# Gated cross-attention followed by a gated top-2 mixture-of-experts feed-forward

A Trainium2 kernel in raw Bass, and a series of changes to it. Each change is traced through the code, then its result is given.

The first half runs 1024 tokens as four groups of two 128-token tiles through normalisation, cross-attention, residual, a second normalisation and routing. GpSimd then scatters each token's fp16 high and low parts, target and gate into per-expert regions of `rows_dram`, and SP adds padding rows behind each expert's rows. In the second half 23 expert tiles pass through two slots: SP loads `in_rows`, the tensor engine transposes and multiplies, ScalarE applies the GELU, VectorE evacuates PSUM and scales by the gate, and GpSimd scatters `y_sb` to `results_dram`. Counting semaphores order the engines, most of them raised once per group or once per tile, and DMA semaphores rise by 16 per transfer. At the end the two results of each token are loaded and added to `x1`.

## The inputs

The reference program's inputs, by name, type and shape:

~~~text
x: float32 [16, 64, 128]
ctx_1024: float32 [16, 64, 128]
g_xattn: float32 [1]
g_ffn: float32 [1]
L0_xattn_Wk: float32 [128, 128]
L0_xattn_Wv: float32 [128, 128]
L0_xattn_bv: float32 [128]
L0_xattn_Wq: float32 [128, 128]
L0_xattn_bq: float32 [128]
L0_xattn_Wo: float32 [128, 128]
L0_xattn_bo: float32 [128]
L0_ffn_gate_w: float32 [8, 128]
L0_ffn_w1: float32 [512, 8, 128]
L0_ffn_b1: float32 [8, 512]
L0_ffn_w2: float32 [128, 8, 512]
L0_ffn_b2: float32 [8, 128]
~~~

## The kernel

This version passes the check below.

~~~python
from contextlib import ExitStack
import concourse.bass as bass
from concourse import mybir
ALU = mybir.AluOpType
ACT = mybir.ActivationFunctionType
AX_X = mybir.AxisListType.X
F32, F16, BF16 = mybir.dt.float32, mybir.dt.float16, mybir.dt.bfloat16
I32, U32 = mybir.dt.int32, mybir.dt.uint32
P = 128
BATCH, SEQ = 16, 64
TOKENS = BATCH * SEQ
TILES = TOKENS // P
GROUP = 2
GROUPS = TILES // GROUP
EXPERTS, TOP_K, FF = 8, 2, 512
BLOCKS = FF // P
SLOTS = TOP_K * TOKENS
REGION = TOKENS + P
PAD_ROW = EXPERTS * REGION
N_TILES = (SLOTS - EXPERTS) // P + EXPERTS
ROW = P + 2
TARGET, GATE = P, P + 1
NO_TARGET = 4 * SLOTS
EPS = 1e-5
WSCALE = 16.0
SCORE_SCALE = float(P) ** -0.5
WQ, WK, WV, WOT, GATEW, BQ, BV, BO, GX, GF = 0, P, 2 * P, 3 * P, 4 * P, 4 * P + 8, 4 * P + 9, 4 * P + 10, 5 * P + 10, 5 * P + 11
WCOLS = 5 * P + 12
def gated_block(nc, x, ctx_t, wpack, biases, w1, w2, out):
    ctx = ExitStack()
    with ctx:
        def sb(name, shape, dt):
            return ctx.enter_context(nc.sbuf_tensor(name, shape, dt))
        def sem(name):
            return ctx.enter_context(nc.semaphore(name))
        rows_dram = nc.dram_tensor("dispatched", [PAD_ROW + P, ROW], I32, kind="Internal").ap()
        results_dram = nc.dram_tensor("results", [SLOTS, P], F32, kind="Internal").ap()
        ident = sb("ident", [P, P], F32)
        ident16 = sb("ident16", [P, P], F16)
        before = sb("before", [P, P], BF16)
        ones = sb("ones", [P, P], BF16)
        ones_col = sb("ones_col", [P, 1], F32)
        iota_i = sb("iota_i", [P, EXPERTS], I32)
        iota_e = sb("iota_e", [P, EXPERTS], F32)
        region_i = sb("region_i", [P, EXPERTS], I32)
        region = sb("region", [P, EXPERTS], F32)
        target = sb("target", [P, TILES, TOP_K], I32)
        pad_rows = sb("pad_rows", [P, ROW], I32)
        minus_half = sb("minus_half", [P, TILES], F32)
        block_sel = sb("block_sel", [P, BLOCKS, P], F16)
        out_sel = sb("out_sel", [P, P], F16)
        tile_i = sb("tile_i", [1, N_TILES, EXPERTS], I32)
        tile_no = sb("tile_no", [1, N_TILES, EXPERTS], F32)
        edge_i = sb("edge_i", [1, EXPERTS, TILES], I32)
        edge = sb("edge", [1, EXPERTS, TILES], F32)
        upto = sb("upto", [1, EXPERTS, EXPERTS], F32)
        x_sb = sb("x_sb", [P, TILES, P], F32)
        ctx_sb = sb("ctx_sb", [P, TOKENS], F32)
        wp = sb("wp", [P, WCOLS], F32)
        bias_in = sb("bias_in", [64, EXPERTS * P], F32)
        w1_sb = sb("w1_sb", [P, EXPERTS, FF], F32)
        w2_sb = sb("w2_sb", [P, EXPERTS, FF], F32)
        w1_hi = sb("w1_hi", [P, EXPERTS, FF], F16)
        w1_lo = sb("w1_lo", [P, EXPERTS, FF], F16)
        w2_hi = sb("w2_hi", [P, EXPERTS, FF], F16)
        w2_lo = sb("w2_lo", [P, EXPERTS, FF], F16)
        bias16 = sb("bias16", [P, EXPERTS, P], F16)
        bias_hi = sb("bias_hi", [64, EXPERTS * P], F16)
        fused = sb("fused", [P, 3 * P + 1], F32)
        tanhs = sb("tanhs", [P, 2], F32)
        out_bias = sb("out_bias", [P, P], F32)
        x_bias = sb("x_bias", [P, TILES, P], F32)
        stats = sb("stats", [P, TILES, 6], F32)
        meanvar = sb("meanvar", [P, TILES, 2], F32)
        var_eps = sb("var_eps", [P, TILES], F32)
        rstd = sb("rstd", [P, TILES], F32)
        xn = sb("xn", [P, TILES, P], F32)
        xn_t = sb("xn_t", [P, GROUPS, GROUP * P], F32)
        q_t = sb("q_t", [P, GROUPS, GROUP * P], F32)
        v_sb = sb("v_sb", [P, GROUPS, GROUP * P], F32)
        s_max = sb("s_max", [P, GROUPS, GROUP], F32)
        s_sub = sb("s_sub", [P, GROUPS, GROUP, SEQ], F32)
        probs = sb("probs", [P, TILES, P], F32)
        p_t = sb("p_t", [P, GROUPS, GROUP * P], F32)
        rden = sb("rden", [P, GROUPS, GROUP], F32)
        rgate = sb("rgate", [P, GROUPS, GROUP], F32)
        x1 = sb("x1", [P, TILES, P], F32)
        stats2 = sb("stats2", [P, TILES, 6], F32)
        meanvar2 = sb("meanvar2", [P, TILES, 2], F32)
        var_eps2 = sb("var_eps2", [P, TILES], F32)
        rstd2 = sb("rstd2", [P, TILES], F32)
        xn2 = sb("xn2", [P, TILES, P], F32)
        xn2_t = sb("xn2_t", [P, GROUPS, GROUP * P], F32)
        logits = sb("logits", [P, TILES, EXPERTS], F32)
        sorted_l = sb("sorted_l", [P, TILES, EXPERTS], F32)
        index = sb("index", [P, TILES, EXPERTS], U32)
        index_f = sb("index_f", [P, TILES, TOP_K], F32)
        choice = sb("choice", [P, TILES, TOP_K, EXPERTS], F32)
        chosen = sb("chosen", [P, TILES, EXPERTS], BF16)
        shifted = sb("shifted", [P, TILES, EXPERTS], F32)
        exps = sb("exps", [P, TILES, EXPERTS], F32)
        exp_sum = sb("exp_sum", [P, TILES], F32)
        exp_rec = sb("exp_rec", [P, TILES], F32)
        gates = sb("gates", [P, TILES, TOP_K], F32)
        place = sb("place", [P, TILES, EXPERTS], F32)
        place_k = sb("place_k", [P, TILES, TOP_K, EXPERTS], F32)
        slot_f = sb("slot_f", [P, TILES, TOP_K], F32)
        slot = sb("slot", [P, TOP_K * TILES], U32)
        rows = sb("rows", [P, TILES, TOP_K, ROW], I32)
        counts = sb("counts", [1, EXPERTS], F32)
        over = sb("over", [1, EXPERTS, TILES], F32)
        n_tiles = sb("n_tiles", [1, EXPERTS], F32)
        upto_n = sb("upto_n", [1, EXPERTS, EXPERTS], F32)
        ends = sb("ends", [1, EXPERTS], F32)
        past = sb("past", [1, N_TILES, EXPERTS], F32)
        past_n = sb("past_n", [1, N_TILES, EXPERTS], F32)
        tile_e = sb("tile_e", [1, N_TILES], F32)
        tile_base = sb("tile_base", [1, N_TILES], F32)
        tile_row = sb("tile_row", [1, N_TILES], F32)
        tile_row2 = sb("tile_row2", [1, N_TILES], F32)
        tile_rows = sb("tile_rows", [1, N_TILES], I32)
        tile_experts = sb("tile_experts", [1, N_TILES], I32)
        fill_rows = sb("fill_rows", [1, EXPERTS], I32)
        in_rows = sb("in_rows", [P, 2, ROW], I32)
        xs_t = sb("xs_t", [P, 2, 2 * P], F16)
        hid = sb("hid", [P, 2, FF], F32)
        hid_hi = sb("hid_hi", [P, 2, FF], F16)
        hid_lo = sb("hid_lo", [P, 2, FF], F16)
        y_sb = sb("y_sb", [P, 2, P], F32)
        ahead = sb("ahead", [P, 2, 2], I32)
        aims = sb("aims", [P, 2, 2], I32)
        row_parts, in_parts = rows[:].bitcast(F16), in_rows[:].bitcast(F16)
        res = sb("res", [P, TOP_K, TILES, P], F32)
        out_sb = sb("out_sb", [P, TILES, P], F32)
        bank = [ctx.enter_context(nc.psum_tensor(f"bank{i}", [P, 512], F32)) for i in range(8)]
        small = [bank[0], bank[4]]
        turn = [bank[1], bank[5]]
        query = [bank[2], bank[6]]
        score = [bank[3], bank[7]]
        DEN, LOGIT, RANK, COUNT = 400, 408, 432, 456
        xs_ps = [bank[0], bank[4]]
        hid_ps = [bank[1], bank[5]]
        y_ps = [bank[2], bank[6]]
        ld_x, ld_ctx, ld_w = [sem(f"ld_x{i}") for i in range(2)], sem("ld_ctx"), sem("ld_w")
        ld_b, ld_w1, ld_w2 = sem("ld_b"), sem("ld_w1"), sem("ld_w2")
        pool_set, consts, dve_set = sem("pool_set"), sem("consts"), sem("dve_set")
        zeroed = sem("zeroed")
        fused_ps, fused_ok, tanh_ok = sem("fused_ps"), sem("fused_ok"), sem("tanh_ok")
        bias_ok, xbias_ok = sem("bias_ok"), sem("xbias_ok")
        dve = sem("dve")
        var_ok, rstd_ok, xn_ok = sem("var_ok"), sem("rstd_ok"), sem("xn_ok")
        v_ps, v_ok = sem("v_ps"), sem("v_ok")
        xnt_ps, xnt_ok, q_ps, q_ok = sem("xnt_ps"), sem("xnt_ok"), sem("q_ps"), sem("q_ok")
        s_ps, sub_ok, prob_ok = sem("s_ps"), sem("sub_ok"), sem("prob_ok")
        pt_ps, pt_ok, o_ps = sem("pt_ps"), sem("pt_ok"), sem("o_ps")
        var2_ok, rstd2_ok, xn2_ok = sem("var2_ok"), sem("rstd2_ok"), sem("xn2_ok")
        x2t_ps, x2t_ok, logit_ps = sem("x2t_ps"), sem("x2t_ok"), sem("logit_ps")
        chosen_ok, rank_ps, shift_ok, exps_ok = sem("chosen_ok"), sem("rank_ps"), sem("shift_ok"), sem("exps_ok")
        hi_ok, row_ok = sem("hi_ok"), sem("row_ok")
        group_done = sem("group_done")
        sent = sem("sent")
        padded, filled = sem("padded"), sem("filled")
        count_ps, table_ok = sem("count_ps"), sem("table_ok")
        w1hi_ok, w1_ok, w2hi_ok, w2_ok, bias16_ok = sem("w1hi_ok"), sem("w1_ok"), sem("w2hi_ok"), sem("w2_ok"), sem("bias16_ok")
        loaded = [sem(f"loaded{i}") for i in range(2)]
        xs_in_ps, xs_ok, hid_in_ps, hid_hi_ok, hid_ok, hid_lo_ok = sem("xs_in_ps"), sem("xs_ok"), sem("hid_in_ps"), sem("hid_hi_ok"), sem("hid_ok"), sem("hid_lo_ok")
        y_in_ps, y_ok, row_read, aim_ok = sem("y_in_ps"), sem("y_ok"), sem("row_read"), sem("aim_ok")
        may_scatter = sem("may_scatter")
        scattered = [sem(f"scattered{i}") for i in range(2)]
        ld_res, out_ok, stored = [sem(f"ld_res{i}") for i in range(4)], sem("out_ok"), sem("stored")
        x_view = x.rearrange("(t p) d -> p t d", p=P)
        out_view = out.rearrange("(t p) d -> p t d", p=P)
        res_view = results_dram.rearrange("(k t p) d -> p k t d", p=P, k=TOP_K)
        HALF = TILES // 2
        def experts_of(g):
            return slice(g * EXPERTS // GROUPS, (g + 1) * EXPERTS // GROUPS)
        def group(g):
            return slice(g * GROUP, (g + 1) * GROUP)
        block = ctx.enter_context(nc.Block())
        @block.sync
        def _(sp):
            for i in range(2):
                sp.dma_start(x_sb[:, i * HALF:(i + 1) * HALF, :], x_view[:, i * HALF:(i + 1) * HALF, :]).then_inc(ld_x[i], 16)
            sp.dma_start(ctx_sb[:], ctx_t).then_inc(ld_ctx, 16)
            sp.dma_start(w1_sb[:], w1).then_inc(ld_w1, 16)
            sp.wait_ge(zeroed, 1)
            for i in range(2):
                sp.dma_start(bias_in[32 * i:32 * i + BLOCKS + 1, :], biases).then_inc(ld_b, 16)
            sp.dma_start(w2_sb[:], w2).then_inc(ld_w2, 16)
            sp.wait_ge(consts, 1)
            sp.dma_start(rows_dram[PAD_ROW:PAD_ROW + P, :], pad_rows[:]).then_inc(padded, 16)
            sp.wait_ge(table_ok, 1)
            for e in range(EXPERTS):
                at = sp.value_load(fill_rows[0:1, e:e + 1], min_val=0, max_val=PAD_ROW - P)
                sp.dma_start(rows_dram[bass.ds(at, P), :], pad_rows[:]).then_inc(filled, 16)
            sp.wait_ge(sent, 16 * SLOTS // P)
            sp.wait_ge(filled, 16 * EXPERTS)
            sp.wait_ge(padded, 16)
            def load_rows(t, i, s):
                at = sp.value_load(tile_rows[0:1, bass.ds(t, 1)], min_val=0, max_val=PAD_ROW)
                if i is not None:
                    sp.wait_ge(row_read, t - 1)
                sp.dma_start(in_rows[:, s, :], rows_dram[bass.ds(at, P), :]).then_inc(loaded[s], 16)
            load_rows(0, None, 0)
            load_rows(1, None, 1)
            with sp.Fori(1, N_TILES // 2) as k:
                load_rows(2 * k, 0, 0)
                load_rows(2 * k + 1, 0, 1)
            load_rows(N_TILES - 1, 0, 0)
            sp.wait_ge(scattered[0], 16 * ((N_TILES + 1) // 2))
            sp.wait_ge(scattered[1], 16 * (N_TILES // 2))
            for i in range(4):
                q = slice(2 * i, 2 * i + 2)
                for k in range(TOP_K):
                    sp.dma_start(res[:, k, q, :], res_view[:, k, q, :]).then_inc(ld_res[i], 16)
            for i in range(4):
                q = slice(2 * i, 2 * i + 2)
                sp.wait_ge(out_ok, i + 1)
                sp.dma_start(out_view[:, q, :], out_sb[:, q, :]).then_inc(stored, 16)
            sp.wait_ge(stored, 64)
        def send(pool, g):
            pool.wait_ge(row_ok, g + 1)
            for t in range(g * GROUP, (g + 1) * GROUP):
                for k in range(TOP_K):
                    j = TOP_K * t + k
                    pool.indirect_dma_start(rows_dram, bass.IndirectOffsetOnAxis(ap=slot[:, j:j + 1], axis=0),
                                            rows[:, t, k, :], None).then_inc(sent, 16)
        @block.gpsimd
        def _(pool):
            n = 0
            for m in (ident, ident16, probs, block_sel, out_sel):
                pool.memset(m[:], 0.0).then_inc(pool_set, 1)
            pool.memset(pad_rows[:], 0).then_inc(pool_set, 1)
            pool.memset(before[:], 1.0).then_inc(pool_set, 1)
            pool.memset(upto[:], 1.0).then_inc(pool_set, 1)
            pool.memset(minus_half[:], -0.5).then_inc(pool_set, 1)
            pool.iota(iota_i[:], [[1, EXPERTS]], base=0, channel_multiplier=0).then_inc(pool_set, 1)
            pool.iota(region_i[:], [[REGION, EXPERTS]], base=0, channel_multiplier=0).then_inc(pool_set, 1)
            pool.iota(target[:], [[P, TILES], [TOKENS, TOP_K]], base=0, channel_multiplier=1).then_inc(pool_set, 1)
            pool.iota(tile_i[:], [[1, N_TILES], [0, EXPERTS]], base=0, channel_multiplier=0).then_inc(pool_set, 1)
            pool.iota(edge_i[:], [[0, EXPERTS], [P, TILES]], base=0, channel_multiplier=0).then_inc(pool_set, 1)
            pool.wait_ge(pool_set, 14)
            pool.affine_select(out=ident[:], in_=ident[:], compare_op=ALU.not_equal, fill=1.0, base=0,
                               pattern=[[-1, P]], channel_multiplier=1).then_inc(pool_set, 1)
            pool.affine_select(out=ident16[:], in_=ident16[:], compare_op=ALU.not_equal, fill=1.0, base=0,
                               pattern=[[-1, P]], channel_multiplier=1).then_inc(pool_set, 1)
            pool.affine_select(out=before[:], in_=before[:], compare_op=ALU.is_gt, fill=0.0, base=0,
                               pattern=[[1, P]], channel_multiplier=-1).then_inc(pool_set, 1)
            pool.affine_select(out=upto[:], in_=upto[:], compare_op=ALU.is_ge, fill=0.0, base=0,
                               pattern=[[1, EXPERTS], [-1, EXPERTS]], channel_multiplier=0).then_inc(pool_set, 1)
            pool.memset(pad_rows[:, TARGET:TARGET + 1], NO_TARGET).then_inc(pool_set, 1)
            for i in range(2):
                if i:
                    pool.wait_ge(pool_set, 21)
                pool.affine_select(out=block_sel[:], in_=block_sel[:], compare_op=ALU.not_equal, fill=1.0,
                                   base=-32 * i, pattern=[[-1, BLOCKS], [0, P]], channel_multiplier=1).then_inc(pool_set, 1)
                pool.affine_select(out=out_sel[:], in_=out_sel[:], compare_op=ALU.not_equal, fill=1.0,
                                   base=-32 * i - BLOCKS, pattern=[[0, P]], channel_multiplier=1).then_inc(pool_set, 1)
            pool.wait_ge(pool_set, 23)
            pool.memset(ones_col[:], 1.0).then_inc(consts, 1)
            for i in range(2):
                h = slice(i * HALF, (i + 1) * HALF)
                pool.wait_ge(var_ok, i + 1)
                pool.tensor_tensor(rstd[:, h], var_eps[:, h], minus_half[:, h], ALU.pow).then_inc(rstd_ok, 1)
            pool.wait_ge(bias_ok, 1)
            pool.tensor_tensor(x_bias[:], x_sb[:], out_bias[:, None, :].to_broadcast((P, TILES, P)), ALU.add).then_inc(xbias_ok, 1)
            for g in range(GROUPS):
                pool.wait_ge(var2_ok, g + 1)
                pool.tensor_tensor(rstd2[:, group(g)], var_eps2[:, group(g)], minus_half[:, group(g)], ALU.pow).then_inc(rstd2_ok, 1)
                if g:
                    send(pool, g - 1)
            send(pool, GROUPS - 1)
            limit = pool.to_reg(SLOTS - 1)
            def scatter(t, s):
                pool.wait_ge(y_ok, t + 1)
                pool.sem_inc(may_scatter, 1)
                pool.indirect_dma_start(results_dram, bass.IndirectOffsetOnAxis(ap=aims[:].bitcast(U32)[:, s, 0:1], axis=0),
                                        y_sb[:, s, :], None, bounds_check=limit,
                                        oob_is_err=False).then_inc(scattered[s], 16)
            with pool.Fori(0, N_TILES // 2) as k:
                scatter(2 * k, 0)
                scatter(2 * k + 1, 1)
            scatter(N_TILES - 1, 0)
        @block.scalar
        def _(act):
            act.dma_start(wp[:], wpack).then_inc(ld_w, 16)
            act.wait_ge(ld_w, 16)
            act.activation(tanhs[:], wp[:, GX:GF + 1], ACT.Tanh).then_inc(tanh_ok, 1)
            act.wait_ge(fused_ps, 1)
            act.activation(fused[:], small[0][:, 0:3 * P + 1], ACT.Copy).then_inc(fused_ok, 1)
            def copy_v(g):
                act.wait_ge(v_ps, g + 1)
                act.activation(v_sb[:, g, :], turn[g % 2][:, 0:GROUP * P], ACT.Copy).then_inc(v_ok, 1)
            def copy_xt(g):
                act.wait_ge(xnt_ps, g + 1)
                act.activation(xn_t[:, g, :], turn[g % 2][:, 0:GROUP * P], ACT.Copy).then_inc(xnt_ok, 1)
            def copy_q(g):
                act.wait_ge(q_ps, g + 1)
                act.activation(q_t[:, g, :], query[g % 2][:, 0:GROUP * P], ACT.Identity,
                               bias=fused[:, 2 * P:2 * P + 1]).then_inc(q_ok, 1)
            def exp_scores(g):
                act.wait_ge(sub_ok, g + 1)
                for h in range(2):
                    half = slice(h * SEQ, (h + 1) * SEQ)
                    act.activation(probs[half, group(g), half], s_sub[half, g, :, :], ACT.Exp,
                                   scale=SCORE_SCALE).then_inc(prob_ok, 1)
            def copy_pt(g):
                act.wait_ge(pt_ps, g + 1)
                act.activation(p_t[:, g, :], query[g % 2][:, 0:GROUP * P], ACT.Copy).then_inc(pt_ok, 1)
            def copy_x2t(g):
                act.wait_ge(x2t_ps, g + 1)
                act.activation(xn2_t[:, g, :], turn[g % 2][:, 0:GROUP * P], ACT.Copy).then_inc(x2t_ok, 1)
            def high_part(g):
                act.wait_ge(xn2_ok, g + 1)
                for k in range(TOP_K):
                    act.activation(row_parts[:, group(g), k, 0:P], xn2[:, group(g), :], ACT.Copy).then_inc(hi_ok, 1)
            def exp_logits(g):
                act.wait_ge(shift_ok, g + 1)
                act.activation(exps[:, group(g), :], shifted[:, group(g), :], ACT.Exp).then_inc(exps_ok, 1)
            for g in range(2):
                copy_v(g)
            act.wait_ge(consts, 1)
            for g in range(GROUPS):
                if g >= 2:
                    copy_v(g)
                copy_xt(g)
                copy_q(g)
                exp_scores(g)
                copy_pt(g)
                copy_x2t(g)
                high_part(g)
                exp_logits(g)
                q = experts_of(g)
                if g == 0:
                    act.wait_ge(ld_w1, 16)
                    act.wait_ge(ld_w2, 16)
                act.activation(w1_hi[:, q], w1_sb[:, q], ACT.Copy, scale=WSCALE).then_inc(w1hi_ok, 1)
                act.activation(w2_hi[:, q], w2_sb[:, q], ACT.Copy, scale=WSCALE).then_inc(w2hi_ok, 1)
            def gelu(t, s, first=False):
                act.wait_ge(hid_in_ps, t + 1)
                if not first:
                    act.wait_ge(y_in_ps, t - 1)
                act.activation(hid_hi[:, s, :], hid_ps[s][:, :], ACT.Gelu_apprx_tanh, scale=1.0 / WSCALE).then_inc(hid_hi_ok, 1)
                act.activation(hid[:, s, :], hid_ps[s][:, :], ACT.Gelu_apprx_tanh, scale=1.0 / WSCALE).then_inc(hid_ok, 1)
            gelu(0, 0, True)
            gelu(1, 1, True)
            with act.Fori(1, N_TILES // 2) as k:
                gelu(2 * k, 0)
                gelu(2 * k + 1, 1)
            gelu(N_TILES - 1, 0)
        @block.tensor
        def _(pe):
            pe.wait_ge(ld_w, 16)
            pe.wait_ge(dve_set, 1)
            ps = small[0]
            pe.matmul(ps[:, 0:P], wp[:, WQ:WQ + P], wp[:, WK:WK + P], start=True, stop=True)
            pe.matmul(ps[:, P:2 * P], wp[:, WV:WV + P], wp[:, WOT:WOT + P], start=True, stop=True)
            pe.matmul(ps[:, 2 * P:2 * P + 1], wp[:, WK:WK + P], wp[:, BQ:BQ + 1], start=True, stop=True)
            pe.matmul(ps[:, 2 * P + 1:3 * P + 1], out_bias[:], wp[:, WOT:WOT + P], start=True, stop=True).then_inc(fused_ps, 1)
            def values(g):
                if g == 0:
                    pe.wait_ge(fused_ok, 1)
                    pe.wait_ge(ld_ctx, 16)
                if g >= 2:
                    pe.wait_ge(x2t_ok, g - 1)
                for j in range(GROUP):
                    t = g * GROUP + j
                    mm = pe.matmul(turn[g % 2][:, j * P:(j + 1) * P], ctx_sb[:, t * P:(t + 1) * P], fused[:, P:2 * P],
                                   start=True, stop=True)
                mm.then_inc(v_ps, 1)
            def norm_t(g):
                if g == 0:
                    pe.wait_ge(consts, 1)
                pe.wait_ge(xn_ok, (g + 1) * GROUP)
                pe.wait_ge(v_ok, g + 1)
                for j in range(GROUP):
                    mm = pe.transpose(turn[g % 2][:, j * P:(j + 1) * P], xn[:, g * GROUP + j, :], ident[:])
                mm.then_inc(xnt_ps, 1)
            def queries(g):
                pe.wait_ge(xnt_ok, g + 1)
                if g >= 2:
                    pe.wait_ge(pt_ok, g - 1)
                pe.matmul(query[g % 2][:, 0:GROUP * P], fused[:, 0:P], xn_t[:, g, :], start=True, stop=True).then_inc(q_ps, 1)
            def scores(g):
                pe.wait_ge(q_ok, g + 1)
                if g >= 2:
                    pe.wait_ge(var2_ok, g - 1)
                for j in range(GROUP):
                    for h in range(2):
                        at = (g * GROUP + j) * P + h * SEQ
                        mm = pe.matmul(score[g % 2][h * SEQ:(h + 1) * SEQ, j * SEQ:(j + 1) * SEQ],
                                       q_t[:, g, j * P + h * SEQ:j * P + (h + 1) * SEQ], ctx_sb[:, at:at + SEQ],
                                       start=True, stop=True)
                mm.then_inc(s_ps, 1)
            def probs_t(g):
                pe.wait_ge(prob_ok, 2 * (g + 1))
                for j in range(GROUP):
                    mm = pe.transpose(query[g % 2][:, j * P:(j + 1) * P], probs[:, g * GROUP + j, :], ident[:])
                mm.then_inc(pt_ps, 1)
            def attend(g):
                pe.wait_ge(pt_ok, g + 1)
                if g >= 2:
                    pe.wait_ge(group_done, g - 1)
                for j in range(GROUP):
                    pe.matmul(small[g % 2][:, DEN + j:DEN + j + 1], p_t[:, g, j * P:(j + 1) * P], ones_col[:],
                              start=True, stop=True)
                for j in range(GROUP):
                    mm = pe.matmul(score[g % 2][:, j * P:(j + 1) * P], p_t[:, g, j * P:(j + 1) * P],
                                   v_sb[:, g, j * P:(j + 1) * P], start=True, stop=True)
                mm.then_inc(o_ps, 1)
            def norm2_t(g):
                pe.wait_ge(xn2_ok, g + 1)
                for j in range(GROUP):
                    mm = pe.transpose(turn[g % 2][:, j * P:(j + 1) * P], xn2[:, g * GROUP + j, :], ident[:])
                mm.then_inc(x2t_ps, 1)
            def route(g):
                pe.wait_ge(x2t_ok, g + 1)
                for j in range(GROUP):
                    at = LOGIT + j * EXPERTS
                    mm = pe.matmul(small[g % 2][:, at:at + EXPERTS], xn2_t[:, g, j * P:(j + 1) * P],
                                   wp[:, GATEW:GATEW + EXPERTS], start=True, stop=True)
                mm.then_inc(logit_ps, 1)
            def ranks(g):
                pe.wait_ge(chosen_ok, g + 1)
                for j in range(GROUP):
                    t = g * GROUP + j
                    at = RANK + j * EXPERTS
                    mm = pe.matmul(small[g % 2][:, at:at + EXPERTS], before[:], chosen[:, t, :], start=True, stop=t == 0)
                    for u in range(t):
                        mm = pe.matmul(small[g % 2][:, at:at + EXPERTS], ones[:], chosen[:, u, :], start=False, stop=u == t - 1)
                mm.then_inc(rank_ps, 1)
            for g in range(2):
                values(g)
            for g in range(GROUPS):
                if g >= 2:
                    values(g)
                norm_t(g)
                queries(g)
                scores(g)
                probs_t(g)
                attend(g)
                norm2_t(g)
                route(g)
                ranks(g)
            pe.wait_ge(group_done, GROUPS - 1)
            for t in range(TILES):
                mm = pe.matmul(small[0][0:1, COUNT:COUNT + EXPERTS], ones[:, 0:1], chosen[:, t, :],
                               start=t == 0, stop=t == TILES - 1)
            mm.then_inc(count_ps, 1)
            def expert_of(t):
                return pe.value_load(tile_experts[0:1, bass.ds(t, 1)], min_val=0, max_val=EXPERTS - 1)
            def turn_rows(t, s, n, first=False):
                pe.wait_ge(loaded[s], 16 * n)
                if not first:
                    pe.wait_ge(xs_ok, t - 1)
                to = xs_ps[s][:, :].bitcast(F16)
                pe.transpose(to[:, 0:P], in_parts[:, s, 0:P], ident16[:])
                pe.transpose(to[:, P:2 * P], in_parts[:, s, P:2 * P], ident16[:]).then_inc(xs_in_ps, 1)
            def may_hidden(t, first=False):
                pe.wait_ge(xs_ok, t + 1)
                if not first:
                    pe.wait_ge(hid_ok, t - 1)
            def hidden(e, s):
                hi, lo = xs_t[:, s, 0:P], xs_t[:, s, P:2 * P]
                pe.matmul(hid_ps[s][:, :], bias16[:, bass.ds(e, 1), :], block_sel[:], start=True, stop=False)
                for b in range(BLOCKS):
                    to = hid_ps[s][:, b * P:(b + 1) * P]
                    pe.matmul(to, w1_hi[:, bass.ds(e, 1), b * P:(b + 1) * P], hi, start=False, stop=False)
                    pe.matmul(to, w1_hi[:, bass.ds(e, 1), b * P:(b + 1) * P], lo, start=False, stop=False)
                    mm = pe.matmul(to, w1_lo[:, bass.ds(e, 1), b * P:(b + 1) * P], hi, start=False, stop=b == BLOCKS - 1)
                mm.then_inc(hid_in_ps, 1)
            def output(t, s, e, first=False):
                pe.wait_ge(hid_hi_ok, t + 1)
                if not first:
                    pe.wait_ge(y_ok, t - 1)
                to = y_ps[s][:, 0:P]
                pe.matmul(to, out_sel[:], bias16[:, bass.ds(e, 1), :], start=True, stop=False)
                for b in range(BLOCKS):
                    pe.matmul(to, hid_hi[:, s, b * P:(b + 1) * P], w2_hi[:, bass.ds(e, 1), b * P:(b + 1) * P], start=False, stop=False)
                    pe.matmul(to, hid_hi[:, s, b * P:(b + 1) * P], w2_lo[:, bass.ds(e, 1), b * P:(b + 1) * P], start=False, stop=False)
                pe.wait_ge(hid_lo_ok, t + 1)
                for b in range(BLOCKS):
                    mm = pe.matmul(to, hid_lo[:, s, b * P:(b + 1) * P], w2_hi[:, bass.ds(e, 1), b * P:(b + 1) * P], start=False, stop=b == BLOCKS - 1)
                mm.then_inc(y_in_ps, 1)
            pe.wait_ge(table_ok, 1)
            pe.wait_ge(w1_ok, GROUPS)
            pe.wait_ge(w2_ok, GROUPS)
            pe.wait_ge(bias16_ok, 1)
            def step(t, s, n, first=False):
                e, e_before = expert_of(t), expert_of(t - 1)
                may_hidden(t, first)
                turn_rows(t + 1, 1 - s, n)
                hidden(e, s)
                output(t - 1, 1 - s, e_before, first)
            turn_rows(0, 0, 1, True)
            e = expert_of(0)
            may_hidden(0, True)
            turn_rows(1, 1, 1, True)
            hidden(e, 0)
            step(1, 1, 2, True)
            e, e_before = expert_of(2), expert_of(1)
            may_hidden(2)
            turn_rows(3, 1, 2)
            hidden(e, 0)
            output(1, 1, e_before, True)
            with pe.Fori(1, N_TILES // 2 - 1) as k:
                step(2 * k + 1, 1, k + 2)
                step(2 * k + 2, 0, k + 2)
            last = N_TILES - 1
            step(last - 1, 1, last // 2 + 1)
            e, e_before = expert_of(last), expert_of(last - 1)
            may_hidden(last)
            hidden(e, 0)
            output(last - 1, 1, e_before)
            output(last, 0, e)
        @block.vector
        def _(v):
            done = 0
            def then(instruction):
                nonlocal done
                instruction.then_inc(dve, 1)
                done += 1
                return done
            v.memset(bias_in[:], 0.0).then_inc(zeroed, 1)
            v.memset(ones[:], 1.0)
            then(v.memset(bias16[:], 0.0))
            v.wait_ge(ld_w, 16)
            v.tensor_copy(out_bias[:], wp[:, BV:BV + 1].to_broadcast((P, P))).then_inc(dve_set, 1)
            for i in range(2):
                tiles = range(i * HALF, (i + 1) * HALF)
                v.wait_ge(ld_x[i], 16)
                for t in tiles:
                    n = then(v.bn_stats(stats[:, t, :], x_sb[:, t, :]))
                v.wait_ge(dve, n)
                for t in tiles:
                    n = then(v.bn_aggr(meanvar[:, t, :], stats[:, t, :]))
                v.wait_ge(dve, n)
                h = slice(i * HALF, (i + 1) * HALF)
                v.tensor_scalar(var_eps[:, h], meanvar[:, h, 1], EPS, None, ALU.add).then_inc(var_ok, 1)
            for t in range(TILES):
                v.wait_ge(rstd_ok, t // HALF + 1)
                v.tensor_scalar(xn[:, t, :], x_sb[:, t, :], meanvar[:, t, 0:1], rstd[:, t:t + 1],
                                ALU.subtract, ALU.mult).then_inc(xn_ok, 1)
            v.wait_ge(fused_ok, 1)
            n = then(v.tensor_tensor(out_bias[:], fused[:, 2 * P + 1:3 * P + 1], wp[:, BO:BO + P], ALU.add))
            v.wait_ge(dve, n)
            v.wait_ge(tanh_ok, 1)
            v.tensor_scalar(out_bias[:], out_bias[:], tanhs[:, 0:1], None, ALU.mult).then_inc(bias_ok, 1)
            v.wait_ge(consts, 1)
            then(v.tensor_copy(iota_e[:], iota_i[:]))
            then(v.tensor_copy(region[:], region_i[:]))
            then(v.tensor_copy(tile_no[:], tile_i[:]))
            then(v.tensor_copy(edge[:], edge_i[:]))
            made = then(v.tensor_copy(rows[:, :, :, TARGET], target[:]))
            def score_max(g):
                s = score[g % 2][:, 0:GROUP * SEQ].rearrange("p (j s) -> p j s", j=GROUP)
                v.wait_ge(s_ps, g + 1)
                n = then(v.tensor_reduce(s_max[:, g, :], s, AX_X, ALU.max))
                v.wait_ge(dve, n)
                v.tensor_tensor(s_sub[:, g, :, :], s, s_max[:, g, :, None].to_broadcast((P, GROUP, SEQ)),
                                ALU.subtract).then_inc(sub_ok, 1)
            def residual(g):
                v.wait_ge(o_ps, g + 1)
                n = then(v.reciprocal(rden[:, g, :], small[g % 2][:, DEN:DEN + GROUP]))
                v.wait_ge(dve, n)
                n = then(v.tensor_scalar(rgate[:, g, :], rden[:, g, :], tanhs[:, 0:1], None, ALU.mult))
                v.wait_ge(dve, n)
                v.wait_ge(xbias_ok, 1)
                for j in range(GROUP):
                    t = g * GROUP + j
                    n = then(v.scalar_tensor_tensor(x1[:, t, :], score[g % 2][:, j * P:(j + 1) * P], rgate[:, g, j:j + 1],
                                                    x_bias[:, t, :], ALU.mult, ALU.add))
                v.wait_ge(dve, n)
                for t in range(g * GROUP, (g + 1) * GROUP):
                    n = then(v.bn_stats(stats2[:, t, :], x1[:, t, :]))
                v.wait_ge(dve, n)
                for t in range(g * GROUP, (g + 1) * GROUP):
                    n = then(v.bn_aggr(meanvar2[:, t, :], stats2[:, t, :]))
                v.wait_ge(dve, n)
                v.tensor_scalar(var_eps2[:, group(g)], meanvar2[:, group(g), 1], EPS, None, ALU.add).then_inc(var2_ok, 1)
            def norm2(g):
                v.wait_ge(rstd2_ok, g + 1)
                for t in range(g * GROUP, (g + 1) * GROUP):
                    m = v.tensor_scalar(xn2[:, t, :], x1[:, t, :], meanvar2[:, t, 0:1], rstd2[:, t:t + 1],
                                        ALU.subtract, ALU.mult)
                m.then_inc(xn2_ok, 1)
            def choose(g):
                v.wait_ge(logit_ps, g + 1)
                n = then(v.tensor_copy(logits[:, group(g), :], small[g % 2][:, LOGIT:LOGIT + GROUP * EXPERTS].rearrange(
                    "p (j e) -> p j e", j=GROUP)))
                v.wait_ge(dve, n)
                for t in range(g * GROUP, (g + 1) * GROUP):
                    n = then(v.max(sorted_l[:, t, :], logits[:, t, :]))
                v.wait_ge(dve, n)
                for t in range(g * GROUP, (g + 1) * GROUP):
                    n = then(v.max_index(index[:, t, :], sorted_l[:, t, :], logits[:, t, :]))
                v.tensor_tensor(shifted[:, group(g), :], sorted_l[:, group(g), :],
                                sorted_l[:, group(g), 0:1].to_broadcast((P, GROUP, EXPERTS)), ALU.subtract).then_inc(shift_ok, 1)
                v.wait_ge(dve, n)
                n = then(v.tensor_copy(index_f[:, group(g), :], index[:, group(g), 0:TOP_K]))
                v.wait_ge(dve, n)
                n = then(v.tensor_tensor(choice[:, group(g), :, :], iota_e[:, None, None, :].to_broadcast((P, GROUP, TOP_K, EXPERTS)),
                                         index_f[:, group(g), :, None].to_broadcast((P, GROUP, TOP_K, EXPERTS)), ALU.is_equal))
                v.wait_ge(dve, n)
                v.tensor_tensor(chosen[:, group(g), :], choice[:, group(g), 0, :], choice[:, group(g), 1, :],
                                ALU.add).then_inc(chosen_ok, 1)
            def fill_rows_of(g):
                for k in range(TOP_K):
                    v.wait_ge(hi_ok, TOP_K * g + k + 1)
                    then(v.tensor_tensor(row_parts[:, group(g), k, P:2 * P], xn2[:, group(g), :], row_parts[:, group(g), k, 0:P], ALU.subtract))
                v.wait_ge(exps_ok, g + 1)
                n = then(v.tensor_reduce(exp_sum[:, group(g)], exps[:, group(g), :], AX_X, ALU.add))
                v.wait_ge(dve, n)
                n = then(v.reciprocal(exp_rec[:, group(g)], exp_sum[:, group(g)]))
                v.wait_ge(dve, n)
                n = then(v.tensor_tensor(gates[:, group(g), :], exps[:, group(g), 0:TOP_K],
                                         exp_rec[:, group(g), None].to_broadcast((P, GROUP, TOP_K)), ALU.mult))
                v.wait_ge(dve, n)
                then(v.tensor_scalar(rows[:].bitcast(F32)[:, group(g), :, GATE], gates[:, group(g), :], tanhs[:, 1:2],
                                     1.0 / WSCALE, ALU.mult, ALU.mult))
                v.wait_ge(rank_ps, g + 1)
                v.tensor_tensor(place[:, group(g), :], small[g % 2][:, RANK:RANK + GROUP * EXPERTS].rearrange("p (j e) -> p j e", j=GROUP),
                                region[:, None, :].to_broadcast((P, GROUP, EXPERTS)), ALU.add).then_inc(group_done, 1)
                v.wait_ge(group_done, g + 1)
                n = then(v.tensor_tensor(place_k[:, group(g), :, :], choice[:, group(g), :, :],
                                         place[:, group(g), None, :].to_broadcast((P, GROUP, TOP_K, EXPERTS)), ALU.mult))
                v.wait_ge(dve, n)
                n = then(v.tensor_reduce(slot_f[:, group(g), :], place_k[:, group(g), :, :], AX_X, ALU.add))
                v.wait_ge(dve, n)
                v.tensor_copy(slot[:, TOP_K * g * GROUP:TOP_K * (g + 1) * GROUP],
                              slot_f[:, group(g), :].rearrange("p t k -> p (t k)")).then_inc(row_ok, 1)
            def split_weights(g):
                q = experts_of(g)
                v.wait_ge(w1hi_ok, g + 1)
                v.scalar_tensor_tensor(w1_lo[:, q, :], w1_sb[:, q, :], WSCALE, w1_hi[:, q, :], ALU.mult, ALU.subtract).then_inc(w1_ok, 1)
                v.wait_ge(w2hi_ok, g + 1)
                v.scalar_tensor_tensor(w2_lo[:, q, :], w2_sb[:, q, :], WSCALE, w2_hi[:, q, :], ALU.mult, ALU.subtract).then_inc(w2_ok, 1)
            v.wait_ge(dve, made)
            for g in range(GROUPS):
                score_max(g)
                residual(g)
                norm2(g)
                choose(g)
                fill_rows_of(g)
                split_weights(g)
            v.wait_ge(count_ps, 1)
            n = then(v.tensor_copy(counts[:], small[0][0:1, COUNT:COUNT + EXPERTS]))
            v.wait_ge(dve, n)
            then(v.tensor_tensor(fill_rows[:], counts[:], region[0:1, :], ALU.add))
            n = then(v.tensor_tensor(over[:], counts[:, :, None].to_broadcast((1, EXPERTS, TILES)), edge[:], ALU.is_gt))
            v.wait_ge(dve, n)
            n = then(v.tensor_reduce(n_tiles[:], over[:], AX_X, ALU.add))
            v.wait_ge(dve, n)
            n = then(v.tensor_tensor(upto_n[:], upto[:], n_tiles[:, None, :].to_broadcast((1, EXPERTS, EXPERTS)), ALU.mult))
            v.wait_ge(dve, n)
            n = then(v.tensor_reduce(ends[:], upto_n[:], AX_X, ALU.add))
            v.wait_ge(dve, n)
            n = then(v.tensor_tensor(past[:], tile_no[:], ends[:, None, :].to_broadcast((1, N_TILES, EXPERTS)), ALU.is_ge))
            v.wait_ge(dve, n)
            then(v.tensor_reduce(tile_e[:], past[:], AX_X, ALU.add))
            n = then(v.tensor_tensor(past_n[:], past[:], n_tiles[:, None, :].to_broadcast((1, N_TILES, EXPERTS)), ALU.mult))
            v.wait_ge(dve, n)
            n = then(v.tensor_reduce(tile_base[:], past_n[:], AX_X, ALU.add))
            v.wait_ge(dve, n)
            then(v.tensor_scalar(tile_experts[:], tile_e[:], float(EXPERTS - 1), None, ALU.min))
            n = then(v.tensor_tensor(tile_row[:], tile_no[:, :, 0], tile_base[:], ALU.subtract))
            v.wait_ge(dve, n)
            n = then(v.tensor_scalar(tile_row2[:], tile_e[:], float(REGION // P), None, ALU.mult))
            v.wait_ge(dve, n)
            n = then(v.tensor_tensor(tile_base[:], tile_row[:], tile_row2[:], ALU.add))
            v.wait_ge(dve, n)
            v.tensor_scalar(tile_rows[:], tile_base[:], float(P), float(PAD_ROW), ALU.mult, ALU.min).then_inc(table_ok, 1)
            v.wait_ge(ld_b, 32)
            n = then(v.tensor_scalar(bias_hi[:], bias_in[:], WSCALE, None, ALU.mult))
            v.wait_ge(dve, n)
            to = bias16[:].rearrange("p e f -> p (e f)")
            v.scalar_tensor_tensor(to[32:64, :], bias_in[32:64, :], WSCALE, bias_hi[32:64, :], ALU.mult, ALU.subtract)
            v.tensor_copy(to[0:32, :], bias_hi[0:32, :]).then_inc(bias16_ok, 1)
            def copy_rows(t, s, first=False):
                v.wait_ge(xs_in_ps, t + 1)
                if not first:
                    v.wait_ge(hid_in_ps, t - 1)
                v.tensor_copy(xs_t[:, s, :], xs_ps[s][:, :].bitcast(F16)[:, 0:2 * P]).then_inc(xs_ok, 1)
                if not first:
                    v.wait_ge(aim_ok, t - 1)
                v.tensor_copy(ahead[:, s, :], in_rows[:, s, TARGET:GATE + 1]).then_inc(row_read, 1)
            def low_part(t, s, first=False):
                v.wait_ge(hid_ok, t + 1)
                if not first:
                    v.wait_ge(y_in_ps, t - 1)
                v.tensor_tensor(hid_lo[:, s, :], hid[:, s, :], hid_hi[:, s, :], ALU.subtract).then_inc(hid_lo_ok, 1)
            def keep_aims(t, s, sent_before):
                v.wait_ge(row_read, t + 1)
                if sent_before is not None:
                    v.wait_ge(scattered[s], 16 * sent_before)
                v.tensor_copy(aims[:, s, :], ahead[:, s, :]).then_inc(aim_ok, 1)
            def gated(t, s):
                v.wait_ge(y_in_ps, t + 1)
                v.wait_ge(aim_ok, t + 1)
                v.tensor_scalar(y_sb[:, s, :], y_ps[s][:, 0:P], aims[:].bitcast(F32)[:, s, 1:2], None,
                                ALU.mult).then_inc(y_ok, 1)
            copy_rows(0, 0, True)
            copy_rows(1, 1, True)
            keep_aims(0, 0, None)
            copy_rows(2, 0)
            low_part(0, 0, True)
            gated(0, 0)
            keep_aims(1, 1, None)
            copy_rows(3, 1)
            low_part(1, 1, True)
            gated(1, 1)
            with v.Fori(1, N_TILES // 2 - 1) as k:
                keep_aims(2 * k, 0, k)
                copy_rows(2 * k + 2, 0)
                low_part(2 * k, 0)
                gated(2 * k, 0)
                keep_aims(2 * k + 1, 1, k)
                copy_rows(2 * k + 3, 1)
                low_part(2 * k + 1, 1)
                gated(2 * k + 1, 1)
            last = N_TILES - 1
            keep_aims(last - 2, 0, last // 2 - 1)
            copy_rows(last, 0)
            low_part(last - 2, 0)
            gated(last - 2, 0)
            keep_aims(last - 1, 1, last // 2 - 1)
            low_part(last - 1, 1)
            gated(last - 1, 1)
            keep_aims(last, 0, last // 2)
            low_part(last, 0)
            gated(last, 0)
            for i in range(4):
                q = slice(2 * i, 2 * i + 2)
                v.wait_ge(ld_res[i], 32)
                n = then(v.tensor_tensor(out_sb[:, q, :], x1[:, q, :], res[:, 0, q, :], ALU.add))
                v.wait_ge(dve, n)
                v.tensor_tensor(out_sb[:, q, :], out_sb[:, q, :], res[:, 1, q, :], ALU.add).then_inc(out_ok, 1)
def kernel(**inputs):
    import numpy as np
    import concourse.bacc as bacc
    from concourse.bass_utils import run_bass_kernel_spmd
    a = {name: np.asarray(value) for name, value in inputs.items()}
    wide = [a["L0_xattn_Wq"], a["L0_xattn_Wk"], a["L0_xattn_Wv"], a["L0_xattn_Wo"].T, a["L0_ffn_gate_w"].T,
            a["L0_xattn_bq"][:, None], a["L0_xattn_bv"][:, None],
            np.broadcast_to(a["L0_xattn_bo"][None, :], (P, P)),
            np.broadcast_to(a["g_xattn"][None, :], (P, 1)), np.broadcast_to(a["g_ffn"][None, :], (P, 1))]
    b1 = a["L0_ffn_b1"].reshape(EXPERTS, BLOCKS, P).transpose(1, 0, 2).reshape(BLOCKS, EXPERTS * P)
    arrays = {
        "x": a["x"].reshape(TOKENS, P),
        "ctx_t": a["ctx_1024"].reshape(TOKENS, P).T,
        "wpack": np.concatenate(wide, axis=1),
        "biases": np.concatenate([b1, a["L0_ffn_b2"].reshape(1, EXPERTS * P)], axis=0),
        "w1": a["L0_ffn_w1"].transpose(2, 1, 0),
        "w2": a["L0_ffn_w2"].reshape(P, EXPERTS, BLOCKS, P).transpose(3, 1, 2, 0).reshape(P, EXPERTS, FF),
    }
    arrays = {f"in_{name}": np.ascontiguousarray(value) for name, value in arrays.items()}
    nc = bacc.Bacc("TRN2", target_bir_lowering=False, num_devices=1)
    args = [nc.dram_tensor(name, value.shape, mybir.dt.from_np(value.dtype), kind="ExternalInput").ap()
            for name, value in arrays.items()]
    out = nc.dram_tensor("out", (TOKENS, P), F32, kind="ExternalOutput").ap()
    gated_block(nc, *args, out)
    result = run_bass_kernel_spmd(nc, [arrays], core_ids=[0])
    return result.results[0]["out"].reshape(BATCH, SEQ, P)
~~~

## The check

Each version is built for the chip and then run in the instruction-level simulator with its race detector on. The run must end, and the outputs must be finite and agree with the reference within bounds. A version can fail by a data race (a PSUM bank conflict among them), a semaphore race, a deadlock, NaN or inf, wrong values, a read of memory that it has not written, or a refusal by the build. The simulator fills memory that was never written with NaN and refuses most reads of bytes that still belong to an earlier tile.

## Change 1, to the kernel above

~~~diff
--- before.py
+++ after.py
@@ -270,12 +270,10 @@
                 if g:
                     send(pool, g - 1)
             send(pool, GROUPS - 1)
-            limit = pool.to_reg(SLOTS - 1)
             def scatter(t, s):
                 pool.wait_ge(y_ok, t + 1)
-                pool.sem_inc(may_scatter, 1)
                 pool.indirect_dma_start(results_dram, bass.IndirectOffsetOnAxis(ap=aims[:].bitcast(U32)[:, s, 0:1], axis=0),
-                                        y_sb[:, s, :], None, bounds_check=limit,
+                                        y_sb[:, s, :], None, bounds_check=SLOTS - 1,
                                         oob_is_err=False).then_inc(scattered[s], 16)
             with pool.Fori(0, N_TILES // 2) as k:
                 scatter(2 * k, 0)
~~~

The change drops the `limit` register and the `may_scatter` increment from `scatter`, and hands `SLOTS - 1` to `bounds_check` as a plain integer. Two things are to be checked: whether the integer bound makes the scatter skip every `NO_TARGET` row in each loop iteration, and whether the wait on `y_ok` alone orders the scatter after the writes of `aims` and `y_sb`.

`SLOTS - 1` is 2047 and `NO_TARGET`, `4 * SLOTS`, is 8192. Real targets come from `pool.iota(target[:], [[P, TILES], [TOKENS, TOP_K]], base=0, channel_multiplier=1)`, which yields p + 128t + 1024k, from 0 to 2047. `limit` was loaded once ahead of the loop and no later line wrote it, so all 23 scatters compared against 2047. The literal is the same number and does not depend on `k`. Each 8192 lies above it, and `oob_is_err=False` keeps such a row from being an error, so it is skipped on every trip.

`keep_aims` raises `aim_ok` on its copy into `aims[:, s, :]`. `gated` executes `v.wait_ge(aim_ok, t + 1)` before the instruction that writes `y_sb` and raises `y_ok`, so `y_ok` at t + 1 stands for both buffers.

For reuse, `keep_aims(2 * k, 0, k)` waits for `scattered[0]` at 16k, which is all k earlier scatters of that slot, and the next `y_sb` write follows through `aim_ok`. No wait names `may_scatter`, so dropping its increment removes no ordering.

Verdict: it passes the check.

Result: the version passed the check.

## Change 2, to the kernel above

~~~diff
--- before.py
+++ after.py
@@ -45,7 +45,7 @@
         region_i = sb("region_i", [P, EXPERTS], I32)
         region = sb("region", [P, EXPERTS], F32)
         target = sb("target", [P, TILES, TOP_K], I32)
-        pad_rows = sb("pad_rows", [P, ROW], I32)
+        pad_rows = sb("pad_rows", [P, ROW], F16)
         minus_half = sb("minus_half", [P, TILES], F32)
         block_sel = sb("block_sel", [P, BLOCKS, P], F16)
         out_sel = sb("out_sel", [P, P], F16)
@@ -106,7 +106,7 @@
         place_k = sb("place_k", [P, TILES, TOP_K, EXPERTS], F32)
         slot_f = sb("slot_f", [P, TILES, TOP_K], F32)
         slot = sb("slot", [P, TOP_K * TILES], U32)
-        rows = sb("rows", [P, TILES, TOP_K, ROW], I32)
+        rows = sb("rows", [P, TILES, TOP_K, ROW], F16)
         counts = sb("counts", [1, EXPERTS], F32)
         over = sb("over", [1, EXPERTS, TILES], F32)
         n_tiles = sb("n_tiles", [1, EXPERTS], F32)
@@ -121,7 +121,7 @@
         tile_rows = sb("tile_rows", [1, N_TILES], I32)
         tile_experts = sb("tile_experts", [1, N_TILES], I32)
         fill_rows = sb("fill_rows", [1, EXPERTS], I32)
-        in_rows = sb("in_rows", [P, 2, ROW], I32)
+        in_rows = sb("in_rows", [P, 2, ROW], F16)
         xs_t = sb("xs_t", [P, 2, 2 * P], F16)
         hid = sb("hid", [P, 2, FF], F32)
         hid_hi = sb("hid_hi", [P, 2, FF], F16)
~~~

The change declares `pad_rows`, `rows` and `in_rows` as F16 and leaves `ROW` and the I32 `rows_dram` as they were. Two things are to be checked: whether both fp16 parts, the target and the gate fit within `ROW` columns of the retyped buffers, and whether the row DMAs to and from `rows_dram` carry the bytes unchanged.

`ROW` is 130, so each retyped row holds 130 fp16 columns, 260 bytes. `row_parts`, which is `rows[:].bitcast(F16)`, used to have 260 columns and now has 130. The high part takes columns 0 to 127, but the low part is written to `row_parts[:, group(g), k, P:2 * P]`, columns 128 to 255, of which only two exist, and one of those is `TARGET`. `GATE`, 129, is also outside the F32 view, which has 65 columns. The parts do not fit.

That fault stands in the tensor and vector programs. The sync program is printed ahead of them and holds the first row DMA: `sp.dma_start(rows_dram[PAD_ROW:PAD_ROW + P, :], pad_rows[:])`. Its source is F16 and its destination I32, with 130 elements per row on both sides. This is therefore no byte copy: every element would have to be converted.

The Trainium skill, under "DMA: Bandwidth & Descriptors", ties a cast during DMA to GpSimd's software descriptors and says the split is enforced at build time. SP uses hardware descriptors, so the build refuses this store before it reaches the slices.

Verdict: the build refuses it.

Result: the version was refused by the build.

~~~text
ValueError: only gpsimd can initiate dmas that cast (dtypes that differ, or float32r to float32r), but attempted to cast in_=AP(tensor=SBTensorHandle(name='pad_rows', shape=VecI64([128, 130]), dtype=dt.float16, base_partition=0, manual_sbuf_range=None, manual_base_name=None, donated_from=None), offset=0, ap=[[130, 128], [1, 130]], const_val=None, runtime_checks=(), dep_tracking_offset=None) to out=AP(tensor=DRamTensorHandle(name='dispatched', shape=VecI64([9344, 130]), dtype=dt.int32, base_partition=0, manual_sbuf_range=None, manual_base_name=None, donated_from=None), offset=1198080, ap=[[130, 128], [1, 130]], const_val=None, runtime_checks=(), dep_tracking_offset=None)
  line 761, in kernel: gated_block(nc, *args, out)
  line 180, in gated_block: @block.sync
[cut]
~~~

## Change 3, to the kernel above

~~~diff
--- before.py
+++ after.py
@@ -18,7 +18,7 @@
 REGION = TOKENS + P
 PAD_ROW = EXPERTS * REGION
 N_TILES = (SLOTS - EXPERTS) // P + EXPERTS
-ROW = P + 2
+ROW = 2 * P + 4
 TARGET, GATE = P, P + 1
 NO_TARGET = 4 * SLOTS
 EPS = 1e-5
@@ -33,7 +33,7 @@
             return ctx.enter_context(nc.sbuf_tensor(name, shape, dt))
         def sem(name):
             return ctx.enter_context(nc.semaphore(name))
-        rows_dram = nc.dram_tensor("dispatched", [PAD_ROW + P, ROW], I32, kind="Internal").ap()
+        rows_dram = nc.dram_tensor("dispatched", [PAD_ROW + P, ROW], F16, kind="Internal").ap()
         results_dram = nc.dram_tensor("results", [SLOTS, P], F32, kind="Internal").ap()
         ident = sb("ident", [P, P], F32)
         ident16 = sb("ident16", [P, P], F16)
~~~

The change widens `ROW` to `2 * P + 4` and declares `rows_dram` as F16, while `pad_rows`, `rows` and `in_rows` stay I32. Two things are to be checked: whether every column of `rows` that `send` copies has been written, and whether a row's bits pass unchanged from `rows` through `rows_dram` to `in_rows`.

`ROW` is now 260, and `rows` stays I32, so a row has 260 four-byte columns. The two fp16 parts fill `row_parts` columns 0 to 255, which are I32 columns 0 to 127; `TARGET` and `GATE` are 128 and 129. No line writes columns 130 to 259, yet `send` passes `rows[:, t, k, :]` whole. That is a read of unwritten memory, but it would occur only when the kernel runs.

`rows_dram` is F16 with 260 columns, and the SBUF side is I32 with 260 columns. The element counts agree while the widths differ, so each transfer would convert values between integer and fp16 instead of moving bits. The first such transfer in the program text is SP's padding store, `sp.dma_start(rows_dram[PAD_ROW:PAD_ROW + P, :], pad_rows[:])`, with an I32 source and an F16 destination.

The Trainium skill's DMA page allows a cast during a transfer only on GpSimd's software path; SP's hardware-generated descriptors cannot do it, and the restriction is enforced while building. The build stops at this store, so the unwritten columns are never read.

Verdict: the build refuses it.

Result: the version was refused by the build.

~~~text
ValueError: only gpsimd can initiate dmas that cast (dtypes that differ, or float32r to float32r), but attempted to cast in_=AP(tensor=SBTensorHandle(name='pad_rows', shape=VecI64([128, 260]), dtype=dt.int32, base_partition=0, manual_sbuf_range=None, manual_base_name=None, donated_from=None), offset=0, ap=[[260, 128], [1, 260]], const_val=None, runtime_checks=(), dep_tracking_offset=None) to out=AP(tensor=DRamTensorHandle(name='dispatched', shape=VecI64([9344, 260]), dtype=dt.float16, base_partition=0, manual_sbuf_range=None, manual_base_name=None, donated_from=None), offset=2396160, ap=[[260, 128], [1, 260]], const_val=None, runtime_checks=(), dep_tracking_offset=None)
  line 761, in kernel: gated_block(nc, *args, out)
  line 180, in gated_block: @block.sync
[cut]
~~~
